# A change to a kernel

A Trainium2 kernel in raw Bass. Each change is traced through the code before it is run; then its result is given, and at the end why.

## The inputs

From the reference program:

~~~python
kernel_name = 'mk_xattn_ffn_d1_seqx_r2_2a8f8b'
~~~

The reference program's inputs, by name, type and shape:

~~~text
x: float32 [32, 256, 512]
ctx_1024: float32 [32, 256, 512]
mask_SxS2_bk0: bool [256, 256]
L0_xattn_wq: float32 [512, 512]
L0_xattn_bq: float32 [512]
L0_xattn_wk: float32 [512, 512]
L0_xattn_bk: float32 [512]
L0_xattn_wv: float32 [512, 512]
L0_xattn_bv: float32 [512]
L0_xattn_wo: float32 [512, 512]
L0_xattn_bo: float32 [512]
L0_ffn_w_gate: float32 [512, 8]
L0_ffn_c_fc: float32 [8, 512, 1536]
L0_ffn_c_proj: float32 [8, 768, 512]
~~~

## The kernel

This version passes the check below. Parts that the changes do not touch are left out, as marked.

~~~python
import concourse.bass as bass
from concourse import mybir
F32 = mybir.dt.float32
F32R = mybir.dt.float32r
I32 = mybir.dt.int32
U32 = mybir.dt.uint32
U8 = mybir.dt.uint8
ALU = mybir.AluOpType
ACT = mybir.ActivationFunctionType
X_AXIS = mybir.AxisListType.X
P = 128
BATCH, SEQ, D = 32, 256, 512
HEADS, DK = 16, 32
TILES = SEQ // P
DC = D // P
HPC = P // DK
TOKENS = BATCH * SEQ
EXPERTS, TOP_K, CAPACITY = 8, 2, 2048
DFF = 3 * D
GATE = DFF // 2
MC = GATE // P
SLOTS = CAPACITY // P
# ... lines 23 to 28 stand in the diff
SCALE = float(DK) ** -0.5
LAG = 3
PASSES = ((0, 0), (0, 1), (1, 0))
HALVES = 2
STACKED = 16 * len(PASSES) * HPC
W_ORDER = (1, 0, 2, 3)
def need(eng, sem, value):
    if isinstance(value, int) and value <= 0:
        return
    eng.wait_ge(sem, value)
def is_step(n, number):
    return isinstance(n, int) and n == number
def settle(eng):
    eng.nop(nofuse=True)
def attention_block(nc, x, ctx_t, mask, w_attn, b_qk, b_v, b_o, w_gate, out, xn2_rows, table):
# ... lines 44 to 47 left out
    with ExitStack() as stack:
        def sb(name, shape, dt=F32):
            return stack.enter_context(nc.sbuf_tensor(name, shape, dt))
        def ps(name, shape):
            return stack.enter_context(nc.psum_tensor(name, shape, F32))
        def sem(name):
            return stack.enter_context(nc.semaphore(name))
        w_hi = sb("w_hi", [P, 4, DC, D], F32R)
        w_lo = sb("w_lo", [P, 4, DC, D], F32R)
        w_parts = (w_hi, w_lo)
        wg = sb("wg", [P, DC, EXPERTS])
        bias_qk = sb("bias_qk", [P, 2, DC])
        bias_v = sb("bias_v", [P, D])
        bias_o = sb("bias_o", [P, D])
        mask_u8 = sb("mask_u8", [P, TILES, SEQ], U8)
        mask_add = sb("mask_add", [P, TILES, SEQ])
        row_any = sb("row_any", [P, TILES])
        ident = sb("ident", [P, P])
        before = sb("before", [P, P])
# ... lines 67 to 72 left out
        xin = sb("xin", [P, 2, TILES, D])
        xn = sb("xn", [P, TILES, D])
        xt = [sb("xt_hi", [P, DC, SEQ], F32R), sb("xt_lo", [P, DC, SEQ], F32R)]
        x_bo = sb("x_bo", [P, TILES, D])
        zeros = x_bo[:, 0, :]
        cin = sb("cin", [P, DC, SEQ])
        ct = [sb("ct_hi", [P, 2, DC, SEQ], F32R), sb("ct_lo", [P, 2, DC, SEQ], F32R)]
# ... lines 80 to 86 left out
        low = sb("low", [P, 4, TILES])
# ... lines 88 to 93 left out
        w_raw = [a.rearrange("p a t (c i) -> p (a t c) i", i=i).rearrange("p (c j) i -> p c (j i)", j=D // i)
# ... lines 95 to 114 left out
        place_i = sb("place_i", [P, TILES, TOP_K], I32)
        rec = sb("rec", [P, TILES, TOP_K, 2], I32)
# ... lines 117 to 121 left out
        setup_loaded = sem("setup_loaded")
        w_loaded = [sem(f"w_loaded{i}") for i in range(4)]
        w_hi_done = sem("w_hi_done")
        w_split = sem("w_split")
        pool_const = sem("pool_const")
        dve_const = sem("dve_const")
# ... lines 128 to 133 left out
        ln1_rstd = sem("ln1_rstd")
        xn_ready = sem("xn_ready")
        xt_full = sem("xt_full")
        xt_hi_done = sem("xt_hi_done")
        xt_split = sem("xt_split")
        ct_hi_done = sem("ct_hi_done")
        ct_split = sem("ct_split")
        xbo_ready = sem("xbo_ready")
# ... lines 142 to 147 left out
        stacked = [[sem(f"{name}_stacked{half}") for half in range(HALVES)] for name in "qk"]
# ... lines 149 to 179 left out
        rec_ready = sem("rec_ready")
        rec_stored = sem("rec_stored")
        def steps(eng, step):
            for n in range(-2, LOOPED):
                step(n, n % 2)
            with eng.Fori(LOOPED // 2, (BATCH - 3) // 2) as j:
                step(j * 2 + 1, 1, inner=True)
                step(j * 2 + 2, 0, inner=True)
            for n in range(BATCH - 3, BATCH + 1):
# ... lines 189 to 194 stand in the diff
        def has(n, inner, ahead):
            return inner or 0 <= n + ahead < BATCH
        def load_c(eng, n):
            need(eng, ct_split, n * DC)
            settle(eng)
# ... lines 200 to 216 stand in the diff
                    chunks = slice(half * DC // HALVES, (half + 1) * DC // HALVES)
                    need(sp, scored, (n - 1) * HEADS + (half + 1) * HEADS // HALVES)
                    settle(sp)
                    sp.wait_ge((q_ready, k_ready)[which], n * DC + (half + 1) * DC // HALVES)
                    for r in range(HPC):
                        for i, parts in enumerate(PASSES):
                            source = qk[parts[which]][r * DK:(r + 1) * DK, which, chunks, :]
                            sp.dma_start(stacks[which][i * DK:(i + 1) * DK, chunks, r, :].bitcast(F32),
                                         source.bitcast(F32)).then_inc(stacked[which][half], 16)
# ... lines 226 to 233 stand in the diff
                        for e in range(EXPERTS):
                            sp.dma_start(table[e * CAPACITY:(e + 1) * CAPACITY, :].rearrange(
                                "(p s) r -> p s r", p=P), default_rec[:, :, :]).then_inc(defaults_stored, 16)
                        sp.dma_start(out[TOKENS:TOKENS + P, :], zeros).then_inc(defaults_stored, 16)
                        sp.dma_start(xn2_rows[TOKENS:TOKENS + P, :], zeros).then_inc(defaults_stored, 16)
                        return
                    if has(n, inner, 0):
# ... lines 241 to 246 left out
                sp.wait_ge(defaults_stored, 16 * (EXPERTS + 2))
                sp.wait_ge(x2_stored, 16 * BATCH)
                sp.wait_ge(xn2_stored, 16 * BATCH)
            @block.gpsimd
            def _(pool):
                nc.gpsimd.memset(ident[:, :], 0.0).then_inc(pool_const, 1)
                nc.gpsimd.memset(before[:, :], 0.0).then_inc(pool_const, 1)
                nc.gpsimd.memset(zeros, 0.0).then_inc(pool_const, 1)
                nc.gpsimd.iota(default_rec[:, :, 0], pattern=[[0, SLOTS]], base=TOKENS,
                               channel_multiplier=1).then_inc(pool_const, 1)
                nc.gpsimd.iota(default_rec[:, :, 1], pattern=[[0, SLOTS]], base=0,
                               channel_multiplier=0).then_inc(pool_const, 1)
                nc.gpsimd.memset(half_pow[:, :], -0.5).then_inc(pool_const, 1)
                pool.wait_ge(pool_const, 6)
                nc.gpsimd.affine_select(out=ident[:, :], in_=ident[:, :], compare_op=ALU.not_equal, fill=1.0,
                                        base=0, pattern=[[-1, P]], channel_multiplier=1).then_inc(pool_const, 1)
                nc.gpsimd.affine_select(out=before[:, :], in_=before[:, :], compare_op=ALU.is_ge, fill=1.0,
                                        base=0, pattern=[[-1, P]], channel_multiplier=1).then_inc(pool_const, 1)
                nc.gpsimd.iota(expert_ids[:, :], pattern=[[1, EXPERTS]], base=0, channel_multiplier=0,
                               allow_small_or_imprecise_dtypes=True).then_inc(pool_const, 1)
                nc.gpsimd.iota(list_base[:, :, :], pattern=[[0, TILES], [CAPACITY, EXPERTS]], base=0,
# ... lines 268 to 273 stand in the diff
                    nc.gpsimd.tensor_scalar(shifted[:, which, :], moments[:, which, :, 1], LN_EPS, 0.0,
                                            ALU.add, ALU.add).then_inc(shift_done, 1)
                    pool.wait_ge(shift_done, count)
                    nc.gpsimd.tensor_tensor(rstd[:, which, :], shifted[:, which, :], half_pow[:, :],
                                            ALU.pow).then_inc(rstd_done, 1)
                def step(n, p, inner=False):
                    q = 1 - p
                    for s in range(HEADS):
                        g = n * HEADS + s
                        if (s == 0 and has(n, inner, -1)) or (s > 0 and has(n, inner, 0)):
                            r = (s - 1) % 4
                            pool.wait_ge(inverted, g)
                            settle(pool)
                            for t in range(TILES):
# ... lines 288 to 334 stand in the diff
                def step(n, p, inner=False):
                    q = 1 - p
# ... lines 337 to 347 stand in the diff
                            need(act, wo_full, n * TILES)
                        nc.scalar.copy(at[0][:, slot, :], attn_ps[slot % 2][:, 0:SEQ]).then_inc(at_hi_done, 1)
                    for s in range(HEADS):
                        g = n * HEADS + s
                        if tail if s < LAG else heads:
# ... lines 353 to 355 left out
                            nc.scalar.copy(probs_t[:, r], probs_t_ps[r][:, :, :]).then_inc(turned_copied, 1)
# ... lines 357 to 359 left out
                        if heads:
                            act.wait_ge(masked, g + 1)
                            need(act, turned, g - 3)
                            for t in range(TILES):
                                last = nc.scalar.activation(probs[:, s % 4, t, :], neg_scores[:, s % 2, t, :],
                                                            ACT.Exp, scale=-1.0, bias=low[:, s % 4, t:t + 1],
                                                            accum_out=row_sum[:, s % 4, t:t + 1])
                            last.then_inc(exped, 1)
                        if s in (0, 3) and proj:
                            t = s // 3
                            if t == 0:
                                need(act, q_full, (n + 1) * 2)
# ... lines 372 to 378 stand in the diff
                            settle(act)
                            act.dma_start(out_rows[n - 1], x2).then_inc(x2_stored, 16)
                        if s == 8 and tail:
# ... lines 382 to 388 stand in the diff
                            act.wait_ge((q_full, k_full)[which], (n + 1) * 2 + half + 1)
                            need(act, stacked[which][half], (n + 1) * STACKED)
                            if is_step(n, -1):
                                act.wait_ge(dve_const, 4)
                                act.wait_ge(setup_loaded, 80)
                            for i in range(2):
                                m = half * 2 + i
# ... lines 396 to 401 stand in the diff
                            attn_hi(n * DC + (s - LAG) // HPC - 1, (s - LAG) // HPC - 1)
                        if s in (9, 11) and tail:
# ... lines 404 to 406 left out
                            nc.scalar.copy(x2t[:, :, t * P:(t + 1) * P], bank_of(X, p)[:, :].rearrange(
                                "p (c i) -> p c i", c=DC)).then_inc(x2t_ready, 1)
                steps(act, step)
            @block.vector
# ... lines 411 to 426 stand in the diff
                    for t in range(TILES):
                        nc.vector.bn_stats(stats[:, which, t, :], source[:, t, :]).then_inc(chain, 1)
                    dve.wait_ge(chain, base + TILES)
                    settle(dve)
# ... lines 431 to 433 left out
                def normalise(which, source, dst, done):
                    for t in range(TILES):
                        last = nc.vector.tensor_scalar(dst[:, t, :], source[:, t, :], moments[:, which, t, 0:1],
                                                       rstd[:, which, t:t + 1], ALU.subtract, ALU.mult)
                    last.then_inc(done, 1)
                def step(n, p, inner=False):
                    q = 1 - p
                    heads = has(n, inner, 0)
                    proj = has(n, inner, 1)
                    tail = has(n, inner, -1)
                    def split_w(i):
                        m = W_ORDER[i]
                        dve.wait_ge(w_hi_done, i + 1)
                        nc.vector.scalar_tensor_tensor(w_lo[:, m, :, :], w_raw[i], 1.0 if m else -SCALE,
                                                       w_hi[:, m, :, :].bitcast(F32), ALU.mult,
# ... lines 449 to 454 stand in the diff
                            need(dve, attended, n * HEADS)
                        nc.vector.tensor_tensor(v[:, q, t, :], bank_of(Y, p)[:, :], bias_v[:, :],
                                                ALU.add).then_inc(v_ready, 1)
                    def attn_lo(group, slot):
                        dve.wait_ge(at_hi_done, group + 1)
                        nc.vector.tensor_tensor(at[1][:, slot, :], attn_ps[slot % 2][:, 0:SEQ],
                                                at[0][:, slot, :].bitcast(F32), ALU.subtract).then_inc(at_split, 1)
                    for s in range(HEADS):
# ... lines 463 to 478 left out
                        if s in (1, 4) and proj:
                            t = s // 3
                            dve.wait_ge(xt_hi_done, (n + 1) * TILES + t + 1)
                            nc.vector.tensor_tensor(xt[1][:, :, t * P:(t + 1) * P],
                                                    bank_of((X, Y)[t], p)[:, :].rearrange("p (c i) -> p c i", c=DC),
                                                    xt[0][:, :, t * P:(t + 1) * P].bitcast(F32),
                                                    ALU.subtract).then_inc(xt_split, 1)
                        if s - 1 in QK_AT and proj:
                            which, half, role = QK_AT[s - 1]
                            dve.wait_ge(qk_hi_done[which], (n + 1) * DC + half * 2 + 2)
                            for i in range(2):
                                m = half * 2 + i
                                nc.vector.scalar_tensor_tensor(
                                    qk[1][:, which, m, :], bank_of(role, p)[:, i * SEQ:(i + 1) * SEQ],
                                    bias_qk[:, which, m:m + 1], qk[0][:, which, m, :].bitcast(F32), ALU.add,
# ... lines 494 to 499 stand in the diff
                            attn_lo(n * DC + (s - LAG) // HPC - 1, (s - LAG) // HPC - 1)
                        if s in (4, 5) and tail:
# ... lines 502 to 508 stand in the diff
                        if s == 5 and tail:
                            dve.wait_ge(x2_ready, n * TILES)
                            settle(dve)
                            need(dve, xn2_ready, n - 1)
                            moments_of(1, ln2_step, (n - 1) * TILES, x2, ln2_var)
                        if s == 7 and tail:
                            dve.wait_ge(ln2_rstd, n)
                            need(dve, xn2_stored, (n - 1) * 16)
                            need(dve, x2t_full, (n - 1) * TILES)
# ... lines 518 to 532 stand in the diff
                            need(dve, rec_stored, (n - 1) * 16 * TILES * TOP_K)
                            need(dve, route_step, base)
                            need(dve, rec_ready, n - 1)
                            nc.vector.tensor_copy(logits[:, :, :], bank_of(X, p)[:, 0:TILES * EXPERTS].rearrange(
                                "p (t e) -> p t e", e=EXPERTS)).then_inc(logits_copied, 1)
                            dve.wait_ge(logits_copied, n)
                            settle(dve)
# ... lines 540 to 546 left out
                            nc.vector.tensor_tensor(fall[:, :, :], top[:, :, :],
                                                    top[:, :, 0:1].to_broadcast([P, TILES, 8]),
                                                    ALU.subtract).then_inc(fall_ready, 1)
                            dve.wait_ge(route_step, base + 4)
                            nc.vector.tensor_copy(top_id[:, :, :], top_at[:, :, 0:TOP_K]).then_inc(route_step, 1)
# ... lines 552 to 559 left out
                            nc.vector.tensor_tensor(member[:, :, :], chosen[:, :, 0, :], chosen[:, :, 1, :],
                                                    ALU.add).then_inc(member_ready, 1)
                        if s == 14 and tail:
                            base = (n - 1) * ROUTE + 7
                            dve.wait_ge(weight_exped, n)
                            nc.vector.tensor_reduce(weight_sum[:, :], weight_exp[:, :, :], X_AXIS,
                                                    ALU.add).then_inc(route_step, 1)
# ... lines 567 to 569 left out
                            nc.vector.tensor_tensor(rec[:, :, :, 1].bitcast(F32), weight_exp[:, :, 0:TOP_K],
                                                    weight_inv[:, :, None].to_broadcast([P, TILES, TOP_K]),
                                                    ALU.mult).then_inc(route_step, 1)
                            nc.vector.tensor_copy(rec[:, :, :, 0], tok_ids[:, :, None].to_broadcast(
                                [P, TILES, TOP_K])).then_inc(route_step, 1)
# ... lines 575 to 580 stand in the diff
                            base = (n - 1) * ROUTE + 12
                            dve.wait_ge(place_full, n)
                            places = bank_of(X, p)[:, 0:TILES * EXPERTS].rearrange("p (t e) -> p t e", e=EXPERTS)
                            nc.vector.tensor_scalar(over[:, :, :], places, float(CAPACITY), OVER, ALU.is_ge,
                                                    ALU.mult).then_inc(route_step, 1)
                            nc.vector.tensor_tensor(place[:, :, :], places, list_base[:, :, :],
                                                    ALU.add).then_inc(place_used, 1)
                            for t in range(TILES):
                                if t:
                                    dve.wait_ge(route_step, base + 2)
                                nc.vector.tensor_tensor(members_before[:, :], members_before[:, :], member[:, t, :],
                                                        ALU.add).then_inc(route_step, 1)
                            dve.wait_ge(place_used, n)
                            nc.vector.tensor_tensor(place[:, :, :], place[:, :, :], over[:, :, :],
                                                    ALU.add).then_inc(route_step, 1)
                            dve.wait_ge(route_step, base + 4)
                            for k in range(TOP_K):
                                last = nc.vector.tensor_tensor(place_k[:, :, k, :], chosen[:, :, k, :], place[:, :, :],
                                                               ALU.mult)
                            last.then_inc(place_step, 1)
                            dve.wait_ge(place_step, n * 2 - 1)
                            nc.vector.tensor_reduce(place_f[:, :, :], place_k[:, :, :, :], X_AXIS,
# ... lines 603 to 617 stand in the diff
                                                   ident[:, :])
                    last.then_inc(done, 1)
                def columns(bank, i, m, matrix, rhs):
                    first = True
                    for c in range(DC):
                        for a, b in PASSES:
                            last = nc.tensor.matmul(bank[:, i * SEQ:(i + 1) * SEQ],
# ... lines 625 to 640 left out
                def step(n, p, inner=False):
# ... lines 642 to 647 left out
                    for s in range(HEADS):
# ... lines 649 to 684 left out
                        if s == 0 and proj:
                            pe.wait_ge(xn_ready, n + 2)
                            need(pe, v_ready, (n + 1) * TILES)
                            transposed(bank_of(X, p), xn, 0, xt_full)
                        if s == 1 and proj:
                            if is_step(n, -1):
                                pe.wait_ge(w_split, 1)
# ... lines 692 to 701 left out
                            last.then_inc(k_full, 1)
                        if s == 3 and proj:
# ... lines 704 to 709 stand in the diff
                                pe.wait_ge(v_ready, BATCH * TILES)
                                need(pe, x2_ready, (n - 1) * TILES)
# ... lines 712 to 717 left out
                            rows(bank_of(Y, p), 3, at, 1, wo_full)
                        if s in (6, 7, 8) and proj:
# ... lines 720 to 726 stand in the diff
                                    pe.wait_ge(x2_ready, (n - 1) * TILES + m // 2 + 1)
                                elif m == 0:
# ... lines 729 to 740 left out
                            transposed(bank_of(X, p), xn2, 0, x2t_full)
                        if s == 11 and tail:
# ... lines 743 to 748 stand in the diff
                                    last = nc.tensor.matmul(bank_of(X, p)[:, t * EXPERTS:(t + 1) * EXPERTS],
                                                            x2t[:, c, t * P:(t + 1) * P], wg[:, c, :],
# ... lines 751 to 756 stand in the diff
                                pe.wait_ge(v_ready, (n + 1) * TILES + 1)
                            rows(bank_of(Y, p), 2, [part[:, q] for part in ct], 0 if s == 10 else 1, v_full,
# ... lines 759 to 769 left out
def expert_block(nc, c_fc, c_proj, out, xn2_rows, table):
    from contextlib import ExitStack
    with ExitStack() as stack:
        def sb(name, shape, dt=F32):
            return stack.enter_context(nc.sbuf_tensor(name, shape, dt))
        def ps(name, shape):
            return stack.enter_context(nc.psum_tensor(name, shape, F32))
# ... lines 777 to 784 stand in the diff
        gather_ids = sb("gather_ids", [P, SLOTS, 2], I32)
        recs = sb("recs", [P, SLOTS, 2], I32)
        xg = sb("xg", [P, 2, CT, D])
# ... lines 788 to 790 left out
        ht = [sb("ht_hi", [P, MC, CHUNK], F32R), sb("ht_lo", [P, MC, CHUNK], F32R)]
        y = sb("y", [P, CT, D])
        turn_ps = [ps(f"turn_ps{i}", [P, CHUNK]) for i in range(2)]
        a_ps = [ps(f"a_ps{i}", [P, CHUNK]) for i in range(2)]
        g_ps = [ps(f"g_ps{i}", [P, CHUNK]) for i in range(2)]
        y_ps = [ps(f"y_ps{i}", [P, D]) for i in range(2)]
        ident_ready = sem("ident_ready")
        lists_loaded = sem("lists_loaded")
        fc_loaded = sem("fc_loaded")
        pj_loaded = sem("pj_loaded")
        fc_hi_done = sem("fc_hi_done")
        fc_split = sem("fc_split")
        pj_hi_done = sem("pj_hi_done")
        pj_split = sem("pj_split")
        ids_ready = sem("ids_ready")
        recs_ready = sem("recs_ready")
        gathered = [sem(f"gathered{i}") for i in range(2)]
# ... lines 808 to 810 left out
        up_done = sem("up_done")
# ... lines 812 to 818 left out
        def experts(eng, expert):
            expert(0, False)
            with eng.Fori(1, EXPERTS - 1) as e:
                expert(e, False)
            expert(EXPERTS - 1, True)
        with nc.Block() as block:
            @block.sync
# ... lines 826 to 837 stand in the diff
                nc.gpsimd.memset(ident[:, :], 0.0).then_inc(ident_ready, 1)
                pool.wait_ge(ident_ready, 1)
# ... lines 840 to 842 left out
                def gather(q, i):
# ... lines 844 to 846 left out
                    for t in range(CT):
                        nc.gpsimd.indirect_dma_start(
                            out=xg[:, par, t, :], out_offset=None, in_=xn2_rows[:, :],
                            in_offset=bass.IndirectOffsetOnAxis(
                                ap=gather_ids[:, i * CT + t, 0:1].bitcast(U32), axis=0)).then_inc(gathered[par], 16)
# ... lines 852 to 854 left out
                def expert(e, final):
                    for i in range(CHUNKS):
                        q = e * CHUNKS + i
                        ahead = i < CHUNKS - 1 or not final
                        if i == CHUNKS - 1 and ahead:
                            for par in range(2):
                                pool.wait_ge(gathered[par], e * (8 * CT * CHUNKS) + 8 * CT * CHUNKS)
# ... lines 862 to 873 left out
                        for t in range(CT):
# ... lines 875 to 878 left out
                            nc.gpsimd.indirect_dma_start(
                                out=out[:, :],
                                out_offset=bass.IndirectOffsetOnAxis(
                                    ap=recs[:, i * CT + t, 0:1].bitcast(U32), axis=0),
                                in_=y[:, t, :], in_offset=None, compute_op=ALU.add).then_inc(added, 16)
                experts(pool, expert)
                need(pool, added, 16 * EXPERTS * SLOTS)
# ... lines 886 to 897 stand in the diff
                    nc.scalar.copy(pj[0][:, k, :], pj_raw[:, k, :]).then_inc(pj_hi_done, 1)
                def turn(q, par, c):
# ... lines 900 to 908 stand in the diff
                        q = e * CHUNKS + i
                        for m in range(MC):
                            if i == 0:
                                pj_hi(e, m)
                            if m >= MC - DC and (i < CHUNKS - 1 or not final):
                                turn(q + 1, (i + 1) % 2, m - (MC - DC))
# ... lines 915 to 920 left out
                            nc.scalar.copy(ht[0][:, m, :], hidden[:, m % 2, :]).then_inc(ht_hi_done, 1)
                        for t in range(CT):
# ... lines 923 to 928 left out
                            nc.scalar.activation(y[:, t, :], y_ps[t % 2][:, :], ACT.Copy,
                                                 scale=recs[:, i * CT + t, 1:2].bitcast(F32)).then_inc(y_ready, 1)
                experts(act, expert)
            @block.vector
            def _(dve):
                def low(dst, source, hi, done):
# ... lines 935 to 950 stand in the diff
                        q = e * CHUNKS + i
                        for m in range(MC):
                            if i == 0:
                                dve.wait_ge(pj_hi_done, e * MC + m + 1)
                                low(pj[1][:, m, :], pj_raw[:, m, :], pj[0][:, m, :], pj_split)
                            if m >= MC - DC and (i < CHUNKS - 1 or not final):
                                turn(q + 1, (i + 1) % 2, m - (MC - DC))
                            dve.wait_ge(silu_done, q * MC + m + 1)
                            nc.vector.tensor_tensor(hidden[:, m % 2, :], act_part[:, m % 2, :], g_ps[m % 2][:, :],
                                                    ALU.mult).then_inc(gated, 1)
                            dve.wait_ge(ht_hi_done, q * MC + m + 1)
# ... lines 962 to 967 left out
            def _(pe):
                pe.wait_ge(ident_ready, 2)
                def turn(q, e, i, c):
                    if c == 0:
                        pe.wait_ge(gathered[i % 2], e * (8 * CT * CHUNKS) + 16 * CT * (i // 2 + 1))
# ... lines 973 to 979 left out
                def expert(e, final):
                    for i in range(CHUNKS):
                        q = e * CHUNKS + i
                        need(pe, xt_split, q * DC + DC)
                        for m in range(MC):
                            if m >= MC - DC and i < CHUNKS - 1:
                                turn(q + 1, e, i + 1, m - (MC - DC))
                            elif m >= MC - DC and not final:
                                turn(q + 1, e + 1, 0, m - (MC - DC))
# ... lines 989 to 1000 stand in the diff
                            last.then_inc(up_done, 1)
                        if i == 0:
                            pe.wait_ge(pj_split, e * MC + MC)
                        for t in range(CT):
                            need(pe, y_ready, q * CT + t - 1)
                            first = True
                            for m in range(MC):
                                if t == 0:
                                    pe.wait_ge(ht_split, q * MC + m + 1)
# ... lines 1010 to 1016 left out
def build(nc, x, ctx_t, mask, w_attn, b_qk, b_v, b_o, w_gate, c_fc, c_proj, out):
    xn2_rows = nc.dram_tensor("xn2_rows", [TOKENS + P, D], F32, kind="Internal").ap()
    table = nc.dram_tensor("table", [EXPERTS * CAPACITY, 2], I32, kind="Internal").ap()
# ... lines 1020 to 1050 left out
~~~

## The check

Each version is built for the chip and then run in the instruction-level simulator with its race detector on. The run must end, and the outputs must be finite and agree with the reference within bounds. A version can fail by a data race, a semaphore race, a deadlock, NaN or inf, wrong values, a read of memory that it has not written, or a refusal by the build. The simulator fills memory that was never written with NaN and refuses most reads of bytes that still belong to an earlier tile.

## Change 1, to the kernel above

~~~diff
--- before.py
+++ after.py
@@ -23,6 +23,8 @@
 CHUNK = 512
 CT = CHUNK // P
 CHUNKS = CAPACITY // CHUNK
+PIECE = 2
+PIECES = MC // PIECE
 LN_EPS = 1e-5
 MASKED = 1e9
 OVER = float(1 << 20)
@@ -189,6 +191,7 @@
                 step(n, n % 2)
         X, Y = 0, 1
         QK_AT = {1: (1, 0, Y), 2: (1, 1, X), 7: (0, 0, X), 8: (0, 1, Y)}
+        WEIGHTS_AT = {1: 1, 6: 2, 9: 3}
         LOOPED = 3
         def bank_of(role, p):
             return (bank_a, bank_b)[(role + p) % 2]
@@ -200,17 +203,12 @@
             eng.dma_start(cin[:, :, :], ctx_t[n]).then_inc(c_loaded, 16)
         def load_x(eng, n, p):
             need(eng, xn_ready, n - 1)
-            need(eng, xbo_ready, n - 1)
+            need(eng, xbo_ready, (n - 1) * TILES)
             settle(eng)
             eng.dma_start(xin[:, p, :, :], x_rows[n]).then_inc(x_loaded[p], 16)
         with nc.Block() as block:
             @block.sync
             def _(sp):
-                sp.dma_start(wg[:, :, :], w_gate).then_inc(setup_loaded, 16)
-                sp.dma_start(bias_qk[:, :, :], b_qk).then_inc(setup_loaded, 16)
-                sp.dma_start(bias_v[:, :], b_v).then_inc(setup_loaded, 16)
-                sp.dma_start(bias_o[:, :], b_o).then_inc(setup_loaded, 16)
-                sp.dma_start(mask_u8[:, :, :], mask.rearrange("(t p) k -> p t k", p=P)).then_inc(setup_loaded, 16)
                 def load_w(i):
                     sp.dma_start(w_raw[i], w_attn[W_ORDER[i]]).then_inc(w_loaded[i], 16)
                 def stack_heads(which, n, half):
@@ -226,8 +224,13 @@
                 def step(n, p, inner=False):
                     if is_step(n, -2):
                         load_w(0)
+                        load_x(sp, 0, 0)
                         load_c(sp, 0)
-                        load_x(sp, 0, 0)
+                        sp.dma_start(wg[:, :, :], w_gate).then_inc(setup_loaded, 16)
+                        sp.dma_start(bias_qk[:, :, :], b_qk).then_inc(setup_loaded, 16)
+                        sp.dma_start(bias_v[:, :], b_v).then_inc(setup_loaded, 16)
+                        sp.dma_start(bias_o[:, :], b_o).then_inc(setup_loaded, 16)
+                        sp.dma_start(mask_u8[:, :, :], mask.rearrange("(t p) k -> p t k", p=P)).then_inc(setup_loaded, 16)
                         for i in range(1, 4):
                             load_w(i)
                         sp.wait_ge(pool_const, 8)
@@ -268,6 +271,15 @@
                                channel_multiplier=0, allow_small_or_imprecise_dtypes=True).then_inc(pool_const, 1)
                 nc.gpsimd.iota(tok_ids[:, :], pattern=[[P, TILES]], base=0, channel_multiplier=1,
                                allow_small_or_imprecise_dtypes=True).then_inc(pool_const, 1)
+                def records(count, i):
+                    t, k = divmod(i, TOP_K)
+                    pool.wait_ge(rec_ready, count)
+                    settle(pool)
+                    nc.gpsimd.indirect_dma_start(
+                        out=table[:, :],
+                        out_offset=bass.IndirectOffsetOnAxis(ap=place_i[:, t, k:k + 1].bitcast(U32), axis=0),
+                        in_=rec[:, t, k, :], in_offset=None, bounds_check=EXPERTS * CAPACITY - 1,
+                        oob_is_err=False).then_inc(rec_stored, 16)
                 def root(which, count, var_done, shift_done, rstd_done):
                     pool.wait_ge(var_done, count)
                     settle(pool)
@@ -288,47 +300,40 @@
                                 last = nc.gpsimd.tensor_scalar(probs[:, r, t, :], probs[:, r, t, :],
                                                                row_inv[:, r, t:t + 1], 1.0, ALU.mult, ALU.mult)
                             last.then_inc(normed, 1)
-                        if 1 <= s <= DC and has(n, inner, 2):
-                            c = s - 1
+                        if 9 <= s < 9 + DC and has(n, inner, 2):
+                            c = s - 9
                             b = n + 2
                             if c == 0:
                                 pool.wait_ge(c_loaded, n * 16 + 48)
                                 need(pool, v_full, TILES * (n + 1))
                                 settle(pool)
-                            nc.gpsimd.tensor_copy(ct[0][:, p, c, :], cin[:, c, :]).then_inc(ct_hi_done, 1)
+                            nc.gpsimd.tensor_scalar(ct[0][:, p, c, :], cin[:, c, :], 1.0, 1.0, ALU.mult,
+                                                    ALU.mult).then_inc(ct_hi_done, 1)
                             pool.wait_ge(ct_hi_done, b * DC + c + 1)
                             nc.gpsimd.tensor_tensor(ct[1][:, p, c, :], cin[:, c, :],
                                                     ct[0][:, p, c, :].bitcast(F32),
                                                     ALU.subtract).then_inc(ct_split, 1)
                         if s == 6 and has(n, inner, -1):
                             root(1, n, ln2_var, ln2_shift, ln2_rstd)
-                        if s == 7 and has(n, inner, 0):
+                        if s in (7, 8) and has(n, inner, 0):
+                            t = s - 7
                             pool.wait_ge(x_loaded[p], (n - p) * 8 + 16)
                             if is_step(n, 0):
                                 pool.wait_ge(setup_loaded, 80)
                                 pool.wait_ge(defaults_stored, 16 * (EXPERTS + 2))
                             need(pool, x2_ready, n * TILES)
                             settle(pool)
-                            for t in range(TILES):
-                                last = nc.gpsimd.tensor_tensor(x_bo[:, t, :], xin[:, p, t, :], bias_o[:, :], ALU.add)
-                            last.then_inc(xbo_ready, 1)
-                        if s == 11 and has(n, inner, 2):
+                            nc.gpsimd.tensor_tensor(x_bo[:, t, :], xin[:, p, t, :], bias_o[:, :],
+                                                    ALU.add).then_inc(xbo_ready, 1)
+                        if s == 13 and has(n, inner, 2):
                             root(0, n + 3, ln1_var, ln1_shift, ln1_rstd)
-                        if s == 15 and has(n, inner, -1):
-                            if is_step(n, 1):
+                        if s < TILES * TOP_K and has(n, inner, -2):
+                            if is_step(n, 2) and s == 0:
                                 pool.wait_ge(defaults_stored, 16 * (EXPERTS + 2))
-                            pool.wait_ge(rec_ready, n)
-                            settle(pool)
-                            for t in range(TILES):
-                                for k in range(TOP_K):
-                                    nc.gpsimd.indirect_dma_start(
-                                        out=table[:, :],
-                                        out_offset=bass.IndirectOffsetOnAxis(
-                                            ap=place_i[:, t, k:k + 1].bitcast(U32), axis=0),
-                                        in_=rec[:, t, k, :], in_offset=None,
-                                        bounds_check=EXPERTS * CAPACITY - 1,
-                                        oob_is_err=False).then_inc(rec_stored, 16)
+                            records(n - 1, s)
                 steps(pool, step)
+                for i in range(TILES * TOP_K):
+                    records(BATCH, i)
                 pool.wait_ge(rec_stored, 16 * TILES * TOP_K * BATCH)
             @block.scalar
             def _(act):
@@ -337,11 +342,13 @@
                     heads = has(n, inner, 0)
                     proj = has(n, inner, 1)
                     tail = has(n, inner, -1)
+                    def weights_hi(i):
+                        m = W_ORDER[i]
+                        act.wait_ge(w_loaded[i], 16)
+                        nc.scalar.activation(w_hi[:, m, :, :], w_raw[i], ACT.Copy,
+                                             scale=1.0 if m else -SCALE).then_inc(w_hi_done, 1)
                     if is_step(n, -2):
-                        for i, m in enumerate(W_ORDER):
-                            act.wait_ge(w_loaded[i], 16)
-                            nc.scalar.activation(w_hi[:, m, :, :], w_raw[i], ACT.Copy,
-                                                 scale=1.0 if m else -SCALE).then_inc(w_hi_done, 1)
+                        weights_hi(0)
                     def attn_hi(group, slot):
                         act.wait_ge(attended, group * HPC + HPC)
                         if slot == 0:
@@ -372,7 +379,7 @@
                             act.wait_ge(xt_full, (n + 1) * TILES + t + 1)
                             nc.scalar.copy(xt[0][:, :, t * P:(t + 1) * P], bank_of((X, Y)[t], p)[:, :].rearrange(
                                 "p (c i) -> p c i", c=DC)).then_inc(xt_hi_done, 1)
-                        if s == 5 and has(n, inner, 3):
+                        if s == 14 and has(n, inner, 3):
                             load_c(act, n + 3)
                         if s == 6 and tail:
                             act.wait_ge(x2_ready, n * TILES)
@@ -382,7 +389,7 @@
                             act.wait_ge(xn2_ready, n)
                             settle(act)
                             act.dma_start(xn2_out[n - 1], xn2).then_inc(xn2_stored, 16)
-                        if s == 8 and has(n, inner, 2) and not is_step(n, -2):
+                        if s == 9 and has(n, inner, 2) and not is_step(n, -2):
                             load_x(act, n + 2, p)
                         if s in QK_AT and proj:
                             which, half, role = QK_AT[s]
@@ -396,6 +403,8 @@
                                 nc.scalar.activation(qk[0][:, which, m, :],
                                                      bank_of(role, p)[:, i * SEQ:(i + 1) * SEQ], ACT.Identity,
                                                      bias=bias_qk[:, which, m:m + 1]).then_inc(qk_hi_done[which], 1)
+                        if is_step(n, -1) and s in WEIGHTS_AT:
+                            weights_hi(WEIGHTS_AT[s])
                         if s == LAG and tail:
                             attn_hi(n * DC - 1, DC - 1)
                         if s > LAG and (s - LAG) % HPC == 0 and heads:
@@ -411,16 +420,6 @@
             def _(dve):
                 nc.vector.memset(ones[:, :], 1.0).then_inc(dve_const, 1)
                 nc.vector.memset(members_before[:, :], 0.0).then_inc(dve_const, 1)
-                dve.wait_ge(setup_loaded, 80)
-                nc.vector.tensor_copy(mask_add[:, :, :], mask_u8[:, :, :]).then_inc(dve_const, 1)
-                nc.vector.tensor_scalar(bias_qk[:, 0, :], bias_qk[:, 0, :], -SCALE, None, ALU.mult).then_inc(dve_const, 1)
-                dve.wait_ge(dve_const, 4)
-                nc.vector.tensor_reduce(row_any[:, :], mask_add[:, :, :], X_AXIS, ALU.max).then_inc(dve_const, 1)
-                dve.wait_ge(dve_const, 5)
-                nc.vector.tensor_scalar(mask_add[:, :, :], mask_add[:, :, :], -MASKED, MASKED, ALU.mult,
-                                        ALU.add).then_inc(dve_const, 1)
-                dve.wait_ge(dve_const, 6)
-                dve.wait_ge(pool_const, 11)
                 ROUTE = 16
                 LN = 4
                 def moments_of(which, chain, base, source, var_done):
@@ -449,6 +448,16 @@
                                                        ALU.subtract).then_inc(w_split, 1)
                     if is_step(n, -2):
                         split_w(0)
+                        dve.wait_ge(setup_loaded, 80)
+                        nc.vector.tensor_copy(mask_add[:, :, :], mask_u8[:, :, :]).then_inc(dve_const, 1)
+                        nc.vector.tensor_scalar(bias_qk[:, 0, :], bias_qk[:, 0, :], -SCALE, None, ALU.mult).then_inc(dve_const, 1)
+                        dve.wait_ge(dve_const, 4)
+                        nc.vector.tensor_reduce(row_any[:, :], mask_add[:, :, :], X_AXIS, ALU.max).then_inc(dve_const, 1)
+                        dve.wait_ge(dve_const, 5)
+                        nc.vector.tensor_scalar(mask_add[:, :, :], mask_add[:, :, :], -MASKED, MASKED, ALU.mult,
+                                                ALU.add).then_inc(dve_const, 1)
+                        dve.wait_ge(dve_const, 6)
+                        dve.wait_ge(pool_const, 11)
                     def v_out(t):
                         dve.wait_ge(v_full, (n + 1) * TILES + t + 1)
                         if t == 0:
@@ -494,6 +503,8 @@
                                     ALU.subtract).then_inc((q_ready, k_ready)[which], 1)
                         if s == 0 and tail:
                             attn_lo(n * DC - 2, DC - 2)
+                        if is_step(n, -1) and s in WEIGHTS_AT:
+                            split_w(WEIGHTS_AT[s])
                         if s == LAG and tail:
                             attn_lo(n * DC - 1, DC - 1)
                         if s > LAG + 1 and (s - LAG) % HPC == 1 and heads:
@@ -502,7 +513,7 @@
                             t = s - 4
                             dve.wait_ge(wo_full, n * TILES - TILES + t + 1)
                             if t == 0:
-                                dve.wait_ge(xbo_ready, n)
+                                dve.wait_ge(xbo_ready, n * TILES)
                                 need(dve, logits_full, n - 1)
                             nc.vector.tensor_tensor(x2[:, t, :], bank_of((X, Y)[t], p)[:, :], x_bo[:, t, :],
                                                     ALU.add).then_inc(x2_ready, 1)
@@ -518,15 +529,11 @@
                             normalise(1, x2, xn2, xn2_ready)
                         if s == 11 and proj:
                             v_out(0)
-                        if s == 10 and has(n, inner, 2):
+                        if s == 12 and has(n, inner, 2):
                             dve.wait_ge(x_loaded[p], (n - p) * 8 + 32)
                             settle(dve)
                             need(dve, xn_ready, n + 2)
                             moments_of(0, ln1_step, (n + 2) * TILES, xin[:, p], ln1_var)
-                        if s == 12 and has(n, inner, 2):
-                            dve.wait_ge(ln1_rstd, n + 3)
-                            need(dve, xt_full, (n + 2) * TILES)
-                            normalise(0, xin[:, p], xn, xn_ready)
                         if s == 13 and tail:
                             base = (n - 1) * ROUTE
                             dve.wait_ge(logits_full, n)
@@ -575,6 +582,10 @@
                             dve.wait_ge(route_step, base + 4)
                             nc.vector.tensor_scalar(tok_ids[:, :], tok_ids[:, :], float(SEQ), None,
                                                     ALU.add).then_inc(route_step, 1)
+                        if s == 14 and has(n, inner, 2):
+                            dve.wait_ge(ln1_rstd, n + 3)
+                            need(dve, xt_full, (n + 2) * TILES)
+                            normalise(0, xin[:, p], xn, xn_ready)
                         if s == 15 and proj:
                             v_out(1)
                         if s == 15 and tail:
@@ -603,15 +614,10 @@
                                                     ALU.add).then_inc(place_step, 1)
                             dve.wait_ge(place_step, n * 2)
                             nc.vector.tensor_copy(place_i[:, :, :], place_f[:, :, :]).then_inc(rec_ready, 1)
-                    if is_step(n, -2):
-                        for i in range(1, 4):
-                            split_w(i)
                 steps(dve, step)
             @block.tensor
             def _(pe):
                 pe.wait_ge(pool_const, 11)
-                pe.wait_ge(dve_const, 6)
-                pe.wait_ge(setup_loaded, 80)
                 def transposed(bank, source, t, done):
                     for c in range(DC):
                         last = nc.tensor.transpose(bank[:, c * P:(c + 1) * P], source[:, t, c * P:(c + 1) * P],
@@ -704,6 +710,8 @@
                             pe.wait_ge(k_ready, (n + 1) * DC + 2)
                             transposed(bank_of(Y, p), xn, 1, xt_full)
                         if s == 4 and tail:
+                            if is_step(n, 1):
+                                pe.wait_ge(w_split, 4)
                             if proj:
                                 pe.wait_ge(k_ready, (n + 1) * DC + DC)
                             else:
@@ -720,7 +728,7 @@
                             m = s - 6
                             if m == 0:
                                 if is_step(n, -1):
-                                    pe.wait_ge(w_split, 4)
+                                    pe.wait_ge(w_split, 2)
                                 pe.wait_ge(xt_split, (n + 1) * TILES + 2)
                             if m % 2 == 0:
                                 if tail:
@@ -743,6 +751,9 @@
                             pe.wait_ge(x2t_ready, (n - 1) * TILES + 1)
                             transposed(bank_of(X, p), xn2, 1, x2t_full)
                         if s == 13 and tail:
+                            if is_step(n, 1):
+                                pe.wait_ge(setup_loaded, 80)
+                                pe.wait_ge(dve_const, 6)
                             pe.wait_ge(x2t_ready, n * TILES)
                             for t in range(TILES):
                                 for c in range(DC):
@@ -751,6 +762,8 @@
                                                             start=(c == 0), stop=(c == DC - 1))
                             last.then_inc(logits_full, 1)
                         if s in (10, 12, 14, 15) and proj:
+                            if is_step(n, -1) and s == 10:
+                                pe.wait_ge(w_split, 3)
                             if s == 10:
                                 pe.wait_ge(q_ready, (n + 1) * DC + DC)
                             if s == 12:
@@ -777,8 +790,8 @@
         def sem(name):
             return stack.enter_context(nc.semaphore(name))
         ident = sb("ident2", [P, P])
-        fc_raw = sb("fc_raw", [P, DC, DFF])
-        fc = [sb("fc_hi", [P, DC, DFF], F32R), sb("fc_lo", [P, DC, DFF], F32R)]
+        fc_raw = sb("fc_raw", [P, DC * 2, GATE])
+        fc = [sb("fc_hi", [P, DC * 2, GATE], F32R), sb("fc_lo", [P, DC * 2, GATE], F32R)]
         pj_raw = sb("pj_raw", [P, MC, D])
         pj = [sb("pj_hi", [P, MC, D], F32R), sb("pj_lo", [P, MC, D], F32R)]
         lists = sb("lists", [P, EXPERTS, SLOTS, 2], I32)
@@ -826,12 +839,27 @@
             def _(sp):
                 sp.dma_start(lists[:, :, :, :], table.rearrange("(e p s) r -> p e s r", p=P, s=SLOTS)).then_inc(
                     lists_loaded, 16)
-                sp.dma_start(fc_raw[:, :, :], c_fc[0]).then_inc(fc_loaded, 16)
+                def load_fc(e, j):
+                    cols = slice(j * PIECE * P, (j + 1) * PIECE * P)
+                    sp.dma_start(fc_raw[:, :, cols], c_fc[e].rearrange(
+                        "p c (h i) -> p (c h) i", h=2)[:, :, cols]).then_inc(fc_loaded, 16)
+                load_fc(0, 0)
+                sp.wait_ge(gathered[0], 16 * CT)
+                for j in range(1, PIECES):
+                    load_fc(0, j)
                 sp.dma_start(pj_raw[:, :, :], c_proj[0]).then_inc(pj_loaded, 16)
                 with sp.Fori(1, EXPERTS) as e:
-                    sp.wait_ge(fc_split, e * MC)
-                    sp.dma_start(fc_raw[:, :, :], c_fc[e]).then_inc(fc_loaded, 16)
+                    for j in range(PIECES):
+                        if j == 0:
+                            sp.wait_ge(fc_split, e * MC)
+                            settle(sp)
+                        sp.wait_ge(up_done, e * (CHUNKS * MC) - (CHUNKS - j) * MC + MC // 2)
+                        settle(sp)
+                        load_fc(e, j)
                     sp.wait_ge(pj_split, e * MC)
+                    settle(sp)
+                    sp.wait_ge(up_done, e * (CHUNKS * MC) - MC + MC // 2)
+                    settle(sp)
                     sp.dma_start(pj_raw[:, :, :], c_proj[e]).then_inc(pj_loaded, 16)
             @block.gpsimd
             def _(pool):
@@ -886,12 +914,10 @@
             @block.scalar
             def _(act):
                 def fc_hi(e, m):
-                    act.wait_ge(fc_loaded, e * 16 + 16)
+                    act.wait_ge(fc_loaded, e * (16 * PIECES) + (m // PIECE + 1) * 16)
                     need(act, up_done, e * (CHUNKS * MC) + (m + 1 - MC))
-                    for half in (0, GATE):
-                        last = nc.scalar.copy(fc[0][:, :, half + m * P:half + (m + 1) * P],
-                                              fc_raw[:, :, half + m * P:half + (m + 1) * P])
-                    last.then_inc(fc_hi_done, 1)
+                    cols = slice(m * P, (m + 1) * P)
+                    nc.scalar.copy(fc[0][:, :, cols], fc_raw[:, :, cols]).then_inc(fc_hi_done, 1)
                 def pj_hi(e, k):
                     act.wait_ge(pj_loaded, e * 16 + 16)
                     need(act, down_done, e * SLOTS)
@@ -900,9 +926,10 @@
                     need(act, up_done, (q - 1) * MC)
                     act.wait_ge(turned, q * DC + c + 1)
                     nc.scalar.copy(xt[0][:, par, c, :], turn_ps[c % 2][:, :]).then_inc(xt_hi_done, 1)
+                fc_hi(0, 0)
                 for c in range(DC):
                     turn(0, 0, c)
-                for m in range(MC):
+                for m in range(1, MC):
                     fc_hi(0, m)
                 def expert(e, final):
                     for i in range(CHUNKS):
@@ -935,16 +962,15 @@
                     nc.vector.tensor_tensor(dst, source, hi.bitcast(F32), ALU.subtract).then_inc(done, 1)
                 def fc_lo(e, m):
                     dve.wait_ge(fc_hi_done, e * MC + m + 1)
-                    for half in (0, GATE):
-                        cols = [part[:, :, half + m * P:half + (m + 1) * P] for part in (fc[1], fc_raw, fc[0])]
-                        last = nc.vector.tensor_tensor(cols[0], cols[1], cols[2].bitcast(F32), ALU.subtract)
-                    last.then_inc(fc_split, 1)
+                    cols = slice(m * P, (m + 1) * P)
+                    low(fc[1][:, :, cols], fc_raw[:, :, cols], fc[0][:, :, cols], fc_split)
                 def turn(q, par, c):
                     dve.wait_ge(xt_hi_done, q * DC + c + 1)
                     low(xt[1][:, par, c, :], turn_ps[c % 2][:, :], xt[0][:, par, c, :], xt_split)
+                fc_lo(0, 0)
                 for c in range(DC):
                     turn(0, 0, c)
-                for m in range(MC):
+                for m in range(1, MC):
                     fc_lo(0, m)
                 def expert(e, final):
                     for i in range(CHUNKS):
@@ -989,12 +1015,12 @@
                             if i == 0:
                                 pe.wait_ge(fc_split, e * MC + m + 1)
                             need(pe, gated, q * MC + m - 1)
-                            for bank, half in ((a_ps[m % 2], 0), (g_ps[m % 2], GATE)):
+                            for bank, half in ((a_ps[m % 2], 0), (g_ps[m % 2], 1)):
                                 first = True
                                 for c in range(DC):
                                     for a, b in PASSES:
                                         last = nc.tensor.matmul(bank[:, :],
-                                                                fc[a][:, c, half + m * P:half + (m + 1) * P],
+                                                                fc[a][:, c * 2 + half, m * P:(m + 1) * P],
                                                                 xt[b][:, i % 2, c, :], start=first,
                                                                 stop=(c == DC - 1 and (a, b) == PASSES[-1]))
                                         first = False
~~~

### Trace

1. Hunks in order.
 - Constants `PIECE = 2`, `PIECES = MC // PIECE` = 3, and `WEIGHTS_AT`.
 - `load_x` waits `xbo_ready` times `TILES`.
 - SP prologue: setup DMAs move behind `load_w(0)`, `load_x`, `load_c`.
 - Pool: `records` spread over s 0..3 of the next step; ct split moved to s 9..12, its high part done with `tensor_scalar`; x_bo per tile at s 7, 8; root(0) at s 13.
 - ACT: `weights_hi` at step -1, s 1, 6, 9; `load_c` at 14; `load_x` at 9.
 - DVE: constants moved after `split_w(0)`; moments at 12, normalise at 14, later `split_w` at s 1, 6, 9.
 - PE: start waits on `dve_const`, `setup_loaded` moved to step 1; `w_split` waits 2, 3, 4.
 - Experts: `fc_raw`, `fc` reshaped to [P, 8, 768]; fc loaded in 3 DMAs on `fc_loaded`; loads paced by `up_done`; the fc work for m=0 moved before the turns; matmul index `c * 2 + half`.

2. Records. Step n issues `records(n - 1, s)` for n = 2..32, counts 1..31, and after the loop count 32. `rec_ready` reaches n-1 at DVE step n-1, s 15. DVE step n, s 13 needs `rec_stored` (n-1)*64, which Pool step n, s 0..3 supplies: n=2 gives 64, n=32 gives 1984. Does `rec` or `place_i` get overwritten early? The 64-multiple waits for every DMA so far, so it closes. The defaults wait stands at n=2, s=0.

3. x_bo. Step n, s 7 and 8 give `xbo_ready` 2(n+1). `load_x(act, n + 2, p)` at s 9 needs (n+1)*2, exactly both tiles of batch n, whose xin slot is reused. DVE waits `n * TILES` at step n, covering batch n-1. At n=0 both tiles wait for `defaults_stored`, so the DMA reads of `zeros` are over. Counts agree.

4. Context. Pool at s 9, step n=-2 waits `c_loaded` 16, at n=0 48, and needs `v_full` 2(n+1), which PE finished in step n-1, so ct slot p is free. `load_c(act, n + 3)` at s 14 needs `ct_split` (n+3)*4, which Pool reaches at s 12 of the same step. At n=-2 that is 4. PE uses batch n+1 at step n, after Pool step n-1. No cycle appears in the printed waits.

5. LN1. DVE s 12 waits x for batch n+2 (16 at n=-2 and n=-1), Pool root at 13, DVE normalise at 14 needing `xt_full` (n+2)*2, finished by PE at s 3. The old gaps of one head remain. PE step n+1, s 0 gets `xn_ready` n+3. It holds.

6. Weights. PE waits `w_split` 1 for K, 2 at s 6 for Q, 3 at s 10 for V, 4 at step 1, s 4 for O. `W_ORDER` is (1, 0, 2, 3), so the indices match. DVE s 1 places the `xt_split` before `split_w(1)`, and ACT's s 1 needs only `k_full`, constants and, for `weights_hi(1)`, `w_loaded[1]`, so PE is not starved. `w_raw` is a view of other buffers `a`, and its last reads now come at step -1, s 9. Which buffers is in lines left out; `v` is first written by DVE at s 11, after its own wait on `w_hi_done` 4. Nothing printed breaks it.

7. Moved start waits. PE first reads `wg` at step 1, s 13, behind `setup_loaded` 80 and `dve_const` 6. ACT's bias read waits `dve_const` 4 and `setup_loaded` 80. DVE sets the constants before its loops. `setup_loaded` is waited only at its full total, 5 * 16.

8. Expert layout. `"p c (h i) -> p (c h) i"` gives index c*2+h, i in 0..767. `fc[a][:, c * 2 + half, m * P:(m + 1) * P]` with half 0 or 1 picks the old columns half*768 + m*128. Piece j covers columns 256j..256j+255, which are m = 2j and 2j+1, and ACT's `m // PIECE + 1` names that piece. The values agree. Whether (c h) merges depends on the DRAM view, built in lines left out.

9. Reuse of `fc_raw`. For e=1, j=0 waits `fc_split` 6, meaning all low parts of expert 0 are done, hence all reads of `fc_raw`. Pacing waits for e=1 are `up_done` 3, 9, 15 and for the projection 21; for e=7 they are 147, 153, 159. All are reached within the previous expert, so nothing hangs here.

10. Now `fc_loaded`. Can ACT's wait be met by another piece? The old code had one DMA in flight and waited for its 16. The new code issues `load_fc(0, 0)`, then waits `gathered[0]`, then issues pieces 1 and 2 back to back, all with `then_inc(fc_loaded, 16)`. ACT waits 16 for m=0, 32 for m=2, 48 for m=4. SP waits for no `fc_loaded` value between issues, and `gathered` says nothing of piece 0 having landed. So the waits at 16 and 32 are partial counts over DMAs in flight together.

11. Does queue order close it? The Trainium skill's DMA page says completion is not FIFO per issuing engine, and warns that two DMAs in flight sharing one semaphore let a wait pass before the earlier DMA has landed, asking for one semaphore per slot in flight. Increments of piece 2 can fill the count 32 while piece 1 is partly missing. For e≥1 the `up_done` waits (3, 9, 15 for e=1) space the issues but chain nothing to the landing of an earlier piece. Is an ACT read between them? `fc_hi` for the next expert needs `up_done` e*24 + m - 5, after the pieces are issued, so none retires a piece first.

12. The kernel elsewhere keeps a semaphore per slot: `w_loaded` has four, `x_loaded` two by parity, `stacked` one per half. `setup_loaded` and the `gathered` waits stand at totals. `fc_loaded` is the printed load semaphore read at partial counts with several DMAs outstanding.

13. Weighing. The attention moves close on their counts; the riskiest hidden part is the `w_raw` aliasing. The ordering fault on `fc_loaded` is present on every schedule as an unordered increment against a wait, even if the data usually arrives in time. It would be met as an ambiguous wait before the unordered read of `fc_raw` it permits. The forecast is a semaphore race, with some doubt whether the detector orders DMAs of one queue.

Verdict before the run: it fails with a semaphore race (chance of passing: 27 in 100).

### Result

The version failed with a semaphore race.

~~~text
SemaphoreRace: SP (I-8605) increments semaphore 170:fc_loaded from 16 to 32 and is not ordered after Activation (I-9309)'s wait for it >= 16, which can be met by SP (I-8603) (incremented it to 16) and also by this update: on hardware the wait may pass after either.
~~~

## Trying a fix

Steps 10 and 11 found it: SP's I-8603 and I-8605 are likely pieces 0 and 1, and Activation's I-9309 waits for 16 on 170:fc_loaded. A repair can use a count that only the awaited piece raises: one semaphore per piece, which keeps the overlapping loads.

~~~diff
--- before.py
+++ after.py
@@ -810,5 +810,5 @@
         ident_ready = sem("ident_ready")
         lists_loaded = sem("lists_loaded")
-        fc_loaded = sem("fc_loaded")
+        fc_loaded = [sem(f"fc_loaded{j}") for j in range(PIECES)]
         pj_loaded = sem("pj_loaded")
         fc_hi_done = sem("fc_hi_done")
@@ -843,5 +843,5 @@
                     cols = slice(j * PIECE * P, (j + 1) * PIECE * P)
                     sp.dma_start(fc_raw[:, :, cols], c_fc[e].rearrange(
-                        "p c (h i) -> p (c h) i", h=2)[:, :, cols]).then_inc(fc_loaded, 16)
+                        "p c (h i) -> p (c h) i", h=2)[:, :, cols]).then_inc(fc_loaded[j], 16)
                 load_fc(0, 0)
                 sp.wait_ge(gathered[0], 16 * CT)
@@ -915,5 +915,5 @@
             def _(act):
                 def fc_hi(e, m):
-                    act.wait_ge(fc_loaded, e * (16 * PIECES) + (m // PIECE + 1) * 16)
+                    act.wait_ge(fc_loaded[m // PIECE], e * 16 + 16)
                     need(act, up_done, e * (CHUNKS * MC) + (m + 1 - MC))
                     cols = slice(m * P, (m + 1) * P)
~~~

Each fc_loaded[j] rises by 16 once per expert, so expert e waits for e * 16 + 16. The next load of that piece follows SP's wait for fc_split at e * MC, which comes after ACT's earlier waits and the reads of fc_raw. Two more semaphores are taken, likely within the 256 on the core, of which some are reserved. The remaining risk is a fault later in the expert block, such as SP's wait on gathered[0], whose reuse by chunk 2 is likely ordered through PE's turns. Chance of passing: 85 in 100.

The patched version passed the check.

The run confirms that one semaphore per piece ends the report; the patched version was not run on a chip. The patch cures the fault: a wait of `e * 16 + 16` can be met by its own piece alone. The loads still overlap, at the price of two more semaphores. The forecast's ordering of chunk 2's gathers rests on left-out lines, though the check passed with them. The printed lines show no second place to mend.

## Why change 1 failed

By the message's rule and the DMA page of the Trainium skill, completion is not FIFO per issuing engine, so DMAs in flight on one semaphore can fill each other's count. Before the change one DMA per expert used it, and `sp.wait_ge(fc_split, e * MC)` placed the next after ACT's wait.

A chip could be harmed: by that page the wait may pass with part of piece 0 missing, so the copy can take bytes that the load has not yet written (not run).

The trace in hindsight. The forecast was right, and step 10 decided it. Step 11 added the rule. The counts in steps 2 and 9 hold on a recount.

Step 11's "so none retires a piece first" for later experts rests on left-out lines that place those `fc_hi` calls. Step 6 left the `w_raw` aliasing open, and step 8 the merge of `(c h)`.

The result settles step 13's doubt for this fault: issue of both DMAs by SP did not order the later update after ACT's wait. The patched version keeps the attention moves and the `(c h)` view and passes, so those doubts close for the simulator.

To carry over. When one load is cut into several DMAs, check whether any wait stands at a partial count of a semaphore that a later piece, not ordered after that wait or after the increments it counts, also increments; a wait on unrelated work between the issues does not order them.
